# A change to a kernel

A Trainium2 kernel in raw Bass. Each change is traced through the code before it is run; then its result is given, and at the end why.

## The inputs

The reference program's inputs, by name, type and shape:

~~~text
x: float32 [3125, 128]
src: int32 [100000]
dst: int32 [100000]
edge_attr_32: float32 [100000, 32]
edge_type_8: int32 [100000]
edge_weight: float32 [100000]
L0_gnn_weight: float32 [128, 128]
L0_gnn_bias: float32 [128]
L0_gnn_bn_gamma: float32 [128]
L0_gnn_bn_beta: float32 [128]
L1_gnn_weight: float32 [8, 128, 128]
L2_gnn_att: float32 [8, 32]
L3_gnn_Wq: float32 [128, 128]
L3_gnn_bq: float32 [128]
L3_gnn_Wk: float32 [128, 128]
L3_gnn_bk: float32 [128]
L3_gnn_Wv: float32 [128, 128]
L3_gnn_bv: float32 [128]
L3_gnn_We: float32 [32, 8]
L3_gnn_be: float32 [8]
L3_gnn_Wo: float32 [128, 128]
L3_gnn_bo: float32 [128]
~~~

## The kernel

This version passes the check below. Parts that the changes do not touch are left out, as marked.

~~~python
import concourse.bass as bass
from concourse import mybir
from contextlib import ExitStack
F32 = mybir.dt.float32
BF16 = mybir.dt.bfloat16
I32 = mybir.dt.int32
ALU = mybir.AluOpType
ACT = mybir.ActivationFunctionType
AXX = mybir.AxisListType.X
ENG = mybir.EngineType
P = 128
N = 3125
F = 128
E = 100000
EF = 32
NREL = 8
HEADS = 8
HD = F // HEADS
NB = -(-N // P)
NBX = NB + 1
NLAST = N - (NB - 1) * P
# ... lines 22 to 25 left out
REC = 16
# ... lines 27 to 29 left out
BODY = 16
# ... lines 31 to 37 left out
LN_EPS = 1e-5
# ... lines 39 to 53 left out
QUADS = SPAN // QUAD
# ... lines 55 to 71 left out
NQ_A = -(-(P_CUT * EC // P + NB) // QUAD)
NQ_B = NQ_FULL - NQ_A
STAGES = 2
SUM_LAG = 4
B_COL = 256
# ... lines 77 to 82 stand in the diff
N_FIRST = 1 + QUAD
N_CONSTS = 5 + 7 + 1 + 2 * HEADS
PLACES = P * TM
assert P_CUT * EC % P == 0 and HALVES_A % 2 == 0 and sorted(ORDER) == list(range(NQ_FULL)) and B_COL >= BODIES * 5
# ... lines 87 to 89 left out
def gnn(nc, a, out):
    ctx = ExitStack()
    with ctx:
# ... lines 93 to 110 left out
        X = sb("X", [P, NB, F])
# ... lines 112 to 123 left out
        ones = sb("ones", [P, P])
# ... lines 125 to 139 left out
        vecs = sb("vecs", [P, 7, F])
        hT = sb("hT", [P, 2, F])
        col = sb("col", [P, 8, NB])
        stats = sb("stats", [P, NB, 6])
# ... lines 144 to 155 left out
        some = sb("some", [NBX, 1])
# ... lines 157 to 165 left out
        bn = sb("bn", [P, 4, F])
# ... lines 167 to 169 left out
        banks = ctx.enter_context(nc.psum_tensor("banks", [P, 8, QUAD * P], F32))
        psA = banks[:, 0:4, :].rearrange("p b (a c) -> p (b a) c", c=256)
        psT = banks[:, 4:6, :].rearrange("p b (q c) -> p b q c", c=P)
        psG = banks[:, 6:8, :].rearrange("p b (q c) -> p b q c", c=P)
        block_sums = banks[:, 0:7, :].rearrange("p b (q c) -> p (b q) c", c=P)
# ... lines 175 to 180 left out
        H = work[:, 0:NB * F].rearrange("p (b f) -> p b f", f=F)
        H2 = work[:, NB * F:2 * NB * F].rearrange("p (b f) -> p b f", f=F)
# ... lines 183 to 240 left out
        rel_stage = work[:, NB * F:NB * F + TABS * NREL * F].rearrange("p (r w) -> p r w", r=TABS)
# ... lines 242 to 258 left out
        ident = ident_w[:, HEADS:HEADS + P]
# ... lines 260 to 272 left out
        def rep(ap, n):
            return ap.rearrange("p (o k) -> p o k", o=1).to_broadcast([ap.shape[0], n, ap.shape[1]])
        def blocks_of(engine, row, first, n, top=NB):
# ... lines 276 to 336 left out
        sums_done = sem("sums_done")
# ... lines 338 to 360 left out
        squared = sem("squared")
        ln_var = sem("ln_var")
        ln_sd = sem("ln_sd")
        ln_rs = sem("ln_rs")
        h_blk = sem("h_blk")
        h_rdy = sem("h_rdy")
        h_t = sem("h_t")
# ... lines 368 to 371 left out
        tab_out = [sem(f"tab_out{i}") for i in range(TABS)]
        msgs_done = sem("msgs_done")
        bn_in = sem("bn_in")
        bn_mm = sem("bn_mm")
        bn_var = sem("bn_var")
# ... lines 377 to 392 left out
        squares_at = {"bn": 0}
        tab_late = [len(range(i, NQ_B, TABS)) for i in range(TABS)]
        tab_1 = [len(range(i, NB, TABS)) + tab_late[i] for i in range(TABS)]
        tab_2 = [k + (i < 2) for i, k in enumerate(tab_1)]
        tab_at = {1: tab_1, 2: tab_2, 3: [k + (i < len(KV_PARTS)) for i, k in enumerate(tab_2)]}
        def attr_rounds(engine, start, stop, first, second, steps=range(ATT_STEPS)):
            def round_(g):
                for i in steps:
                    first(g, i)
# ... lines 402 to 404 left out
                round_(start)
            else:
                with engine.Fori(start, stop) as g:
                    round_(g)
# ... lines 409 to 419 stand in the diff
        def steps(body):
            for i in range(BODIES + 2):
                for k in range(4):
                    body(i, k, 4 * i + k, 0 < i <= BODIES)
        def field_out(copy, engine, i):
            engine.wait_ge(group_t, i + 1)
            k = min(P, T - (i // 4) * P)
            ts = slice((i // 4) * P, (i // 4) * P + k)
            ps = psT[:, i % 2, :, 0:k]
            if i % 4 == 0:
                ins = copy(fields[:, 0:4, ts], ps)
            elif i % 4 == 1:
                ins = copy(fields[:, 4, ts], ps[:, 0, :])
            else:
                h = 4 * (i % 4 - 2)
                ins = copy(sc_t[:, ts, h:h + 4].rearrange("p t h -> p h t"), ps)
            ins.then_inc(field_copy[i % 2], 1)
        def late_wait(engine, q):
            engine.wait_ge(tab_out[(q - NQ_A) % TABS], 16 * ((q - NQ_A) // TABS + 1))
        def halves_due(q):
            return HALVES_A * max(q - NQ_A - SUM_LAG, 0) // NQ_B
        def quad_made(engine, q):
            if q < NQ_A:
                engine.wait_ge(quad_rdy, q + 1)
            else:
                engine.wait_ge(stage_rdy, q - NQ_A + 1)
        def sum_set(q):
            return QUAD * (q % 2)
        def pout(b):
            return psA[:, 4 * (b % 2):4 * (b % 2) + 4, :].rearrange("p a b -> p (a b)")
        @block.sync
        def _(sp):
            def edge_rows(dst, name, done):
                for rows in (slice(0, EP16), slice(EP16, EP)):
                    sp.dma_start(dst[rows, :], a[name].rearrange("(p c) -> p c", c=EC)[rows, :]).then_inc(done, 16)
# ... lines 455 to 489 left out
            def load_half(first, h):
                sp.dma_start(msg_seq[:, h, :, :].rearrange("p s w -> p (s w)"),
                             msgs_p[:, bass.ds(first * MSG, HALF * MSG)]).then_inc(msg_in[h], 16)
# ... lines 493 to 515 left out
            for b in range(NB):
                sp.wait_ge(h_out, NB + b + 1)
                sp.wait_ge(h_out_act, b + 1)
                sp.dma_start(rel_table.rearrange("(n r) f -> n (r f)", r=NREL)[b * P:(b + 1) * P, :],
                             rel_stage[:, b % TABS, :]).then_inc(tab_out[b % TABS], 16)
            wait_rows(sp, 2, early[-1])
            wait_rows(sp, 2, late.start)
            sp.dma_start(gat_table.rearrange("(b p) w -> p b w", p=P)[:, :, 0:F], H).then_inc(tab_out[0], 16)
            sp.wait_ge(h_out, 3 * NB)
            sp.dma_start(gat_table.rearrange("(b p) w -> p b w", p=P)[:, :, F:F + HEADS],
                         H2[:, :, 0:HEADS]).then_inc(tab_out[1], 16)
            load_turned("2")
            b0 = 0
            for i, k in enumerate(KV_PARTS):
                sp.wait_ge(h_out, 3 * NB + b0 + k)
                sp.dma_start(kv_table[b0 * P:(b0 + k) * P, :].rearrange("(b p) w -> p b w", p=P),
                             kv_stage[:, b0:b0 + k, :]).then_inc(tab_out[i], 16)
# ... lines 533 to 541 left out
            sp.dma_start(out[(NB - 1) * P:N, :], X[0:NLAST, NB - 1, :]).then_inc(out_done, 16)
            sp.wait_ge(out_done, 48)
        @block.gpsimd
        def _(pool):
# ... lines 546 to 563 left out
            nc.gpsimd.memset(bn[:, :, :], 0.0).then_inc(row_zero, 1)
            pool.wait_ge(work_free, 1)
            pool.wait_ge(h_t, NB)
# ... lines 567 to 605 left out
            for first, top in ((P_CUT * EC // P, TM_A), (TM_A + (E - P_CUT * EC) // P, TM)):
                pool.dma_start(msgs.rearrange("(p t) w -> p t w", t=TM)[:, first:top, :],
                               rep(bn[:, :, :].rearrange("p a f -> p (a f)")[:, 0:MSG], top - first)).then_inc(tail_out, 16)
# ... lines 609 to 624 left out
            pool.wait_ge(bn_in, 1)
# ... lines 626 to 650 left out
        def _(act):
            act.dma_start(X[:, 0:NB - 1, :], a["x"][0:(NB - 1) * P, :].rearrange("(b p) f -> p b f", p=P))\
                .then_inc(x_in, 16)
            act.wait_ge(pads_set, 2)
            for rows in (slice(0, NLAST16), slice(NLAST16, NLAST)):
                act.dma_start(X[rows, NB - 1, :], a["x"][(NB - 1) * P:N, :][rows, :]).then_inc(x_in, 16)
# ... lines 657 to 660 left out
            def load(dst, src):
                act.dma_start(dst, src).then_inc(consts_in, 16)
            def load_consts():
                load(w_rel[:], a["L1_gnn_weight"].rearrange("r i o -> i r o"))
                for i, n in enumerate(("Wq", "Wk", "Wv")):
                    load(wqkv[:, i, :], a["L3_gnn_" + n])
                load(wo[:], a["L3_gnn_Wo"])
                for i, n in enumerate(("L0_gnn_bias", "L0_gnn_bn_gamma", "L0_gnn_bn_beta",
                                       "L3_gnn_bq", "L3_gnn_bk", "L3_gnn_bv", "L3_gnn_bo")):
                    load(vecs[:, i, :], a[n].rearrange("(o n) -> o n", o=1).to_broadcast([P, F]))
# ... lines 671 to 674 left out
                             a["L2_gnn_att"][h, HD * i:HD * (i + 1)].rearrange("(n o) -> n o", o=1))
            def squares(at):
                for i in range(2):
                    act.wait_ge(centred, at + i + 1)
# ... lines 679 to 690 stand in the diff
                act.wait_ge(h_t, n * NB + b + 1)
                nc.scalar.activation(hT[:, b % 2, :], psT[:, b % 2, 0, :], ACT.Copy).then_inc(h_t_sb, 1)
            def soft_out(n, ex):
                ph = f"{n}"
                def apart(q):
                    if q >= QUADS:
                        act.wait_ge(agg, at_agg[ph] + QUAD * (q + 1 - QUADS))
                    for t in range(QUAD * q, QUAD * q + QUAD):
                        ins = nc.scalar.activation(span_oh[:, q % QUADS, t % QUAD, :], iota[:, :], ACT.Abs,
                                                   bias=dst_local[:, t:t + 1], scale=-1.0)
                    ins.then_inc(apart_rdy, 1)
                def together(q):
                    act.wait_ge(apart_rdy, (n - 1) * NQ_FULL + q + 1)
                    nc.scalar.activation(span_oh[:, q % QUADS, :, :], span_oh[:, q % QUADS, :, :], ACT.Relu,
                                         bias=ones[:, 0:1], scale=-1.0).then_inc(oh_rdy, 1)
                def body(i, k, q, linking):
                    done = at_chunk[ph] + i
                    if linking and k == 3:
                        act.wait_ge(diff_turned, done)
                        nc.scalar.activation(ex((i - 1) % CHUNKS),
                                             link_bank[:, 64:64 + P].rearrange("p (t h) -> p t h", h=HEADS),
                                             ACT.Exp, scale=-1.0).then_inc(ex_rdy, 1)
# ... lines 713 to 716 left out
                    if k == 1 and i > 1 and 4 * (i - 2) + 2 < NQ_FULL:
# ... lines 718 to 721 left out
                        nc.scalar.activation(ex_bank.rearrange("p (t h) -> p t h", h=HEADS),
                                             ex((i - 2) % CHUNKS)[:, 2 * QUAD:BODY, :], ACT.Copy)\
                            .then_inc(ex_copied, 1)
                    if linking and k == 2:
                        act.wait_ge(diff_rdy, done)
                        nc.scalar.activation(rescale[:, 1:2], rescale[:, 0:1], ACT.Exp, scale=-1.0)\
# ... lines 728 to 737 left out
            for b in range(NB):
# ... lines 739 to 741 left out
                nc.scalar.activation(nodes[:, b, :], pout(b)[:, 0:F], ACT.Copy).then_inc(h_out, 1)
            act.wait_ge(work_zero, 1)
            def attr_out(g, i):
# ... lines 745 to 747 left out
                nc.scalar.activation(onehot_t[:, i % 2, :, 0:EP], psT[:, i % 2, :, 0:EP], ACT.Copy)\
                    .then_inc(attr_t_sb, 1)
            def biases_out(g, i):
                act.wait_ge(attr_mm, g * ATT_STEPS + (i + 1))
                nc.scalar.activation(recs[0:EP, bass.ds(g * (ATT_STEPS * ATT) + i * ATT, ATT), EE_:EE_ + HEADS],
                                     psG[0:EP, i % 2, 0, :].rearrange("p (c h) -> p c h", h=HEADS), ACT.Copy)\
# ... lines 754 to 759 left out
            for q in range(NQ_FULL):
# ... lines 761 to 764 left out
                nc.scalar.activation(onehot_tq[:, q % TURNED, :, :], ps_turn[q % DEEP], ACT.Copy).then_inc(oht_rdy, 1)
            for q in range(NQ_A, NQ_FULL):
                j, k = q - NQ_A, QUAD * (q % QUADS)
                act.wait_ge(stage_out[j % STAGES], 16 * (j // STAGES + 1))
                if j >= TABS:
                    act.wait_ge(tab_out[j % TABS], 16 * (j // TABS))
                act.wait_ge(quad_out[q % QUADS], 16 * QUAD * (q // QUADS))
                act.dma_start(msg_ring[:, k:k + QUAD, :].rearrange("p s w -> p (s w)"), late_msgs[j])\
                    .then_inc(tab_out[j % TABS], 16)
# ... lines 774 to 792 stand in the diff
                for t in range(QUAD * q, QUAD * q + QUAD):
                    ins = nc.scalar.activation(rel_oh[:, q % REL_BUFS, t % QUAD, :], iota[:, :], ACT.Abs,
                                               bias=dst_local[:, t:t + 1], scale=-1.0)
                ins.then_inc(apart_rdy, 1)
            def together(q):
                act.wait_ge(apart_rdy, q + 1)
                nc.scalar.activation(rel_oh[:, q % REL_BUFS, :, :], rel_oh[:, q % REL_BUFS, :, :], ACT.Relu,
                                     bias=ones[:, 0:1], scale=-1.0).then_inc(oh_rdy, 1)
            def copy_ids(m):
                act.wait_ge(ids_turned, m + 1)
                nc.scalar.activation(scan_id[m % 2], spare_bank.rearrange("p (j c) -> p j c", c=P), ACT.Copy).then_inc(ids_copied, 1)
# ... lines 804 to 811 left out
            std(3)
            for b in range(QUAD):
                norm(2, b)
            for b in range(0, NB, QUAD):
                k = min(QUAD, NB - b)
                for j in range(QUAD):
                    norm(2, b + QUAD + j)
                act.wait_ge(h_t, 2 * NB + b + k)
                nc.scalar.activation(h4T[:, b // QUAD % 2, 0:k, :], psT[:, b // QUAD % 2, 0:k, :], ACT.Copy)\
                    .then_inc(h_t_sb, k)
            soft_out(2, lambda c: gat_ring[:, BODY * c:BODY * (c + 1), F:F + HEADS])
            std(4)
            norm(3, 0)
            norm(3, 1)
            for b in range(NB):
                norm(3, b + 2)
# ... lines 828 to 831 left out
        @block.tensor
        def _(pe):
            def node_products(n, weights):
                def wait_block(b):
# ... lines 836 to 861 stand in the diff
                    wait_rows(pe, 2, b + k - 1)
                    for j in range(k):
                        ins = nc.tensor.transpose(psT[:, b // QUAD % 2, j, :], H[:, b + j, :], ident)
                    ins.then_inc(h_t, k)
                turn_four(0)
                for b in range(0, NB, QUAD):
# ... lines 868 to 873 left out
                    for j in range(k):
                        ins = nc.tensor.matmul(pout(b // QUAD)[:, 16 * j:16 * (j + 1)], h4T[:, b // QUAD % 2, j, :],
                                               att_blk[:], start=True, stop=True)
                    ins.then_inc(h_mm, k)
            def soft_pass(n, rows, width, sum_rows):
                ph = f"{n}"
                def fetch(q, blocks):
# ... lines 881 to 883 left out
                    for j in range(QUAD):
                        ins = nc.tensor.matmul(psG[:, q % 2, j, 0:width], oht_ring[r][:, j * P:(j + 1) * P], rows(blocks[j]),
                                               start=True, stop=True)
                    ins.then_inc(got, 1)
                def zero_sums(at, first):
                    for h in range(2):
                        ins = nc.tensor.matmul(sum_sets[:, at + 2 * h:at + 2 * h + 2, 0:F + HEADS], nil[:, 0:P],
                                               nil.rearrange("p (a w) -> p a w", a=2), start=first, stop=not first)
# ... lines 892 to 903 left out
                held = {"blocks": blocks_of(ENG.PE, 0, 0, BODY)}
                def body(i, k, q, linking):
                    done = at_chunk[ph] + i
                    if linking and k == 0:
                        pe.wait_ge(quad_rdy, at_quad[ph] + min(q, NQ_FULL))
                        pe.wait_ge(diff_rdy, done - 1)
                        nc.tensor.transpose(turn_bank[:, 0:P], sc_ring[:, (i - 1) % CHUNKS, :], ident).then_inc(sc_turned, 1)
                    if q + 1 < NQ_FULL:
                        if k == 3:
                            held["blocks"] = blocks_of(ENG.PE, 0, QUAD * (q + 1), BODY)
                        at = QUAD * ((k + 1) % 4)
                        fetch(q + 1, held["blocks"][at:at + QUAD])
                    if 0 <= q - 8 < NQ_FULL:
                        if k == 0:
                            held["places"] = blocks_of(ENG.PE, 64, QUAD * (q - 8), BODY, QUAD - 1)
                        sum_quad(q - 8, held["places"][QUAD * k:QUAD * k + QUAD])
# ... lines 920 to 925 left out
                    if linking and k == 1:
                        pe.wait_ge(carry_rdy, done)
                        for d in range(2):
                            ins = nc.tensor.matmul(link_bank[:, 32 + d:33 + d], carry_exp[:, d, :],
                                                   ones[0:HEADS, 0:1], start=True, stop=True)
                        ins.then_inc(carry_mm, 1)
                    if linking and k == 2:
                        pe.wait_ge(diff_rdy, done)
                        nc.tensor.transpose(link_bank[:, 64:64 + P], seg_a, ident).then_inc(diff_turned, 1)
                    if linking and k == 3:
                        pe.wait_ge(rescale_rdy, done)
                        pe.wait_ge(ex_rdy, done)
                        nc.tensor.matmul(link_bank[:, 192:192 + HEADS], turned, ident[0:HEADS, 0:HEADS],
# ... lines 939 to 946 stand in the diff
            pe.wait_ge(dve_consts, 1)
            pe.wait_ge(first_in, 16 * N_FIRST)
            node_products(0, [w0[:]])
            def attr_transposes(g, i):
                pe.wait_ge(attr_in[i % ATT_BUFS], g * 32 + 16 * (1 + i // ATT_BUFS))
                for j in range(QUAD):
                    ins = nc.tensor.transpose(
                        psT[:, i % 2, j, 0:EP],
                        attr[0:EP, i % ATT_BUFS, 4 * j:4 * j + 4, :].rearrange("p c f -> p (c f)"),
                        ident[0:EP, 0:EP])
                ins.then_inc(attr_t, 1)
            def bias_products(g, i):
                pe.wait_ge(attr_t_sb, g * ATT_STEPS + (i + 1))
                for j in range(QUAD):
                    k = QUAD * HEADS
                    ins = nc.tensor.matmul(psG[0:EP, i % 2, 0, k * j:k * (j + 1)], onehot_t[:, i % 2, j, 0:EP],
# ... lines 963 to 967 left out
            for i in range(2):
                nc.tensor.matmul(base_ps[0:NBX, 2, i:i + 1], cum[:, 0, i:i + NBX], ones[:, 0:1], start=True, stop=True)
                nc.tensor.matmul(base_ps[0:NBX, 2, 2 + 2 * i:4 + 2 * i], cum[:, 1, i:i + NBX], phase[:], start=True, stop=True)
            nc.tensor.matmul(base_ps[:, 1, 0:2], ones[:], vio[:, 2:4], start=True, stop=True).then_inc(base_mm, 1)
# ... lines 972 to 976 left out
            nc.tensor.matmul(base_ps[:, 0, 0:2 * NB].rearrange("p (a b) -> p a b", b=NB), ones[0:NBX, :],
                             diag[:, 0:2, 0:NB], start=False, stop=True)
            nc.tensor.matmul(base_ps[:, 1, 0:4 * NBX], ones[0:NBX, :],
# ... lines 980 to 1007 left out
            for i in range(4 * TC):
# ... lines 1009 to 1013 left out
                rows = group_rows[c].rearrange("p (e w) -> p e w", w=REC)
# ... lines 1015 to 1018 left out
            def turn(q):
# ... lines 1020 to 1022 left out
                for j in range(QUAD):
                    ins = nc.tensor.transpose(ps_turn[q % DEEP][:, j, :], onehot_q[:, q % HOTS, j, :], ident)
# ... lines 1025 to 1027 left out
            for i, q in enumerate(ORDER):
# ... lines 1029 to 1045 left out
            zero_blocks(True)
            for h in range(TM // HALF):
                if h % 2 == 0:
                    blocks = blocks_of(ENG.PE, 32, HALF * h, BODY) if h < HALVES_A else \
                        blocks_of(ENG.PE, 96, B_COL + HALF * (h - HALVES_A), BODY)
                pe.wait_ge(oh_rdy, at_oh["0b"] + h + 1)
                pe.wait_ge(msg_in[h % RING], 16 * (put_turned[h % RING] + h // RING + 1))
                for j in range(HALF):
                    ins = nc.tensor.matmul(block_sums[:, bass.ds(blocks[HALF * (h % 2) + j], 1), :],
# ... lines 1055 to 1071 stand in the diff
                pe.wait_ge(ids_wide, m + 1)
                pe.wait_ge(ids_copied, m)
                for j in range(min(QUAD, BODIES - QUAD * m)):
                    ins = nc.tensor.transpose(spare_bank[:, j * P:(j + 1) * P], scan_in[m % 2][:, j, :], ident)
                ins.then_inc(ids_turned, 1)
            def spread_ends(i):
                row, half = (0, 0, P - 1, P - 1, 0)[i], slice((i % 2) * (T // 2), (i % 2 + 1) * (T // 2))
# ... lines 1079 to 1081 left out
                nc.tensor.matmul(spare_bank[0:HEADS, 0:what.shape[1]], ident[:, row:row + 1].to_broadcast([P, HEADS]), what,
# ... lines 1083 to 1085 left out
            zero_blocks(True)
            for q in range(NQ_FULL):
# ... lines 1088 to 1095 left out
                for j in range(QUAD):
                    ins = nc.tensor.matmul(block_sums[:, bass.ds(blocks[QUAD * (q % QUAD) + j], 1), :],
# ... lines 1098 to 1100 left out
            zero_blocks(False).then_inc(sums_done, 1)
# ... lines 1102 to 1104 left out
            soft_pass(3, lambda r: nodes[:, bass.ds(r, 1), :], F, lambda s: kv_ring[:, s, F - HEADS:2 * F])
            node_products(4, [wo[:]])
        @block.vector
        def _(dve):
# ... lines 1109 to 1134 stand in the diff
                dve.wait_ge(h_mm, n * NB + b + 1)
                put(b, pout(b)).then_inc(h_out, 1)
            def soft_pass(n, f0, weights, score):
                ph, d0 = f"{n}", (F if f0 == 0 else 0)
                def segments(ch):
# ... lines 1140 to 1145 left out
                    V.tensor_tensor(ends_sel, rep(tile_sel[:], 2), bc(seg_b[:, ::P - 1], BODY), ALU.mult)\
                        .then_inc(ends_rdy, 1)
                def carries(ch):
# ... lines 1149 to 1158 left out
                    for d in range(2):
                        ins = V.tensor_tensor(carry_exp[:, d, :].rearrange("p (t h) -> p t h", h=HEADS),
                                              rep(ident[0:HEADS, 0:HEADS], BODY),
                                              bc(carry[:, d * (BODY + 1):d * (BODY + 1) + BODY], HEADS), ALU.mult)
                    ins.then_inc(carry_rdy, 1)
                def shifts(ch):
# ... lines 1165 to 1174 left out
                    if n == 2:
                        V.scalar_tensor_tensor(seg_a, seg_b, 0.0, turn_bank[:, 0:P], ALU.max, ALU.subtract)
                        V.scalar_tensor_tensor(rescale[:, 0:1], seg_b[0:HEADS, 0:1], 0.0, rescale[:, 2:3],
                                               ALU.max, ALU.subtract).then_inc(diff_rdy, 1)
# ... lines 1179 to 1190 left out
                def scale_first(ch, block):
# ... lines 1192 to 1194 left out
                    rows = acc[:, bass.ds(block, 1), f0:f0 + F].rearrange("p o (h d) -> p (o h) d", d=HD)
                    V.tensor_tensor(rows, rows, bc(by, HD), ALU.mult).then_inc(scaled, 1)
# ... lines 1197 to 1204 left out
                def weigh(i, k, q):
                    if 0 <= q - 8 < NQ_FULL:
                        dve.wait_ge(ex_rdy, at_chunk[ph] + i - 1)
                        rows, ex = weights(QUAD * ((q - 8) % QUADS))
# ... lines 1209 to 1211 left out
                        rows = rows.rearrange("p s (h d) -> p s h d", d=HD)
                        V.tensor_tensor(rows, rows, ex.rearrange("p s (h o) -> p s h o", o=1)
                                        .to_broadcast([P, QUAD, HEADS, HD]), ALU.mult).then_inc(wgt_rdy, 1)
                held = {}
# ... lines 1216 to 1238 left out
            def shares(eps_op, f0):
# ... lines 1240 to 1244 left out
                for i in range(2):
                    bs = nodes_part(i)
# ... lines 1247 to 1251 left out
                    if f0:
                        ins.then_inc(h_rdy, 1)
# ... lines 1254 to 1284 left out
            wait_rows(dve, 0, early[-1])
            V.tensor_tensor(X[:, :, :], X[:, :, :], H, ALU.add).then_inc(work_free, 1)
# ... lines 1287 to 1396 left out
            with dve.If(unsorted):
                dve.wait_ge(rec_out, 16)
                for n in range(2):
# ... lines 1400 to 1417 left out
                    V.tensor_tensor(totc[:], totc[:], tot[:], ALU.subtract).then_inc(so_tot, 1)
# ... lines 1419 to 1430 left out
            for m in range(3):
# ... lines 1432 to 1449 left out
                if m == 2:
                    ps = psA[:, 0:2, :].rearrange("p a b -> p (a b)")
# ... lines 1452 to 1455 left out
                for c in range(2):
                    ps = psA[:, 4 * m + 2 * c:4 * m + 2 * c + 2, :].rearrange("p a b -> p (a b)")[:, 0:T // 2]
# ... lines 1458 to 1465 left out
                for c in range(2):
                    ps = psA[64:96, 2 * c:2 * c + 2, :].rearrange("p a b -> p (a b)")[:, 0:T // 2]
# ... lines 1468 to 1515 left out
            for i, q in enumerate(ORDER):
# ... lines 1517 to 1519 left out
                if q < NQ_A:
                    to, made = msg_ring[:, QUAD * (q % QUADS):QUAD * (q % QUADS) + QUAD, :], quad_rdy
                    if q >= QUADS:
                        dve.wait_ge(quad_out[q % QUADS], 16 * QUAD * (q // QUADS))
                else:
                    j = q - NQ_A
                    to, made = stage[:, j % STAGES, :, :], stage_rdy
                    if j >= STAGES:
                        dve.wait_ge(stage_out[j % STAGES], 16 * (j // STAGES))
                V.tensor_tensor(to[:, :, 0:F], ps_got[i % DEEP],
                                bc(weight[:, QUAD * q:QUAD * q + QUAD], F), ALU.mult)
                V.tensor_copy(to[:, :, F], src_f[:, QUAD * q:QUAD * q + QUAD]).then_inc(made, 1)
            dve.wait_ge(tr_done, NQ_FULL)
            def prepare(h):
# ... lines 1534 to 1538 left out
                V.tensor_tensor(local, msg_seq[:, h % RING, :, F], low, ALU.subtract)\
                    .then_inc(src_sub, 1)
                dve.wait_ge(src_sub, h + 1)
                V.tensor_tensor(onehot[:, b, :, :], rep(iota[:, :], HALF), bc(local, P), ALU.is_equal).then_inc(oh_rdy, 1)
            dve.wait_ge(oh_rdy, at_oh["0b"])
            prepare(0)
            prepare(1)
            prepare(2)
            for h in range(AHEAD, TM // HALF):
                dve.wait_ge(agg, at_agg["0b"] + HALF * (h - AHEAD + 1))
# ... lines 1549 to 1556 stand in the diff
            for i in range(2):
# ... lines 1558 to 1563 stand in the diff
            V.reciprocal(bn[:, 3, :], bn[:, 2, :])
# ... lines 1565 to 1582 stand in the diff
                V.tensor_copy(scan_in[m % 2][:, 0:k, :].rearrange("p a (t h) -> p (a t) h", h=HEADS),
                              bc(dst_id[:, QUAD * BODY * m:BODY * (QUAD * m + k)], HEADS)).then_inc(ids_wide, 1)
            def compare_ids(m):
                k = min(QUAD, BODIES - QUAD * m)
                dve.wait_ge(ids_copied, m + 1)
# ... lines 1588 to 1591 left out
            def set_links():
# ... lines 1593 to 1603 left out
                for row, to in ((linked, links[0]), (firsts, links[1]), (lasts, links[2])):
                    V.tensor_scalar(to, row, -1.0, BIG, ALU.add, ALU.mult)
# ... lines 1606 to 1614 left out
            V.tensor_reduce(tile_sel[:], ident.rearrange("p (t h) -> p t h", h=HEADS), AXX, ALU.add)
            V.tensor_reduce(head_sel[:], ident.rearrange("p (t h) -> p h t", h=HEADS), AXX, ALU.add)
            drain()
            V.tensor_scalar(flags[:, 0:CE], flags[:, 0:CE], -BIG, None, ALU.mult)
            for i in range(5):
                to = ids_row[i // 2][:, (i % 2) * (T // 2):(i % 2 + 1) * (T // 2)] if i < 4 else first_local
                dve.wait_ge(tile_ends, i + 1)
                V.tensor_copy(to, spare_bank[0:HEADS, 0:to.shape[1]]).then_inc(ends_copied, 1)
            set_links()
            V.tensor_tensor(sc_t, sc_t, rep(be[:], T), ALU.add)
            dve.wait_ge(sums_done, 2)
            V.tensor_tensor(X[:, :, :], X[:, :, :], block_sums[:, 0:NB, :], ALU.add)
            drain()
            layernorm(3)
            for b in range(0, NB, QUAD):
                k = min(QUAD, NB - b)
                dve.wait_ge(h_mm, 2 * NB + b + k)
                ps = pout(b // QUAD)[:, 0:16 * k].rearrange("p (j w) -> p j w", w=16)
                V.tensor_copy(H2[:, b:b + k, 0:HEADS], ps[:, :, 0:HEADS])
                V.tensor_copy(s_dst[:, b:b + k, :], ps[:, :, HEADS:2 * HEADS]).then_inc(h_out, k)
            def gat_score(q, to):
                r = q % QUADS
                raw = raws[:, q % 2, :].rearrange("p (s h) -> p s h", h=HEADS)
                V.tensor_tensor(raw, psG[:, q % 2, :, 0:HEADS], gat_ring[:, QUAD * r:QUAD * r + QUAD, F:F + HEADS], ALU.add)\
                    .then_inc(sum_rdy, 1)
                dve.wait_ge(sum_rdy, q + 1)
                V.scalar_tensor_tensor(to, raws[:, q % 2, :], 0.2, raws[:, q % 2, :], ALU.mult, ALU.max)\
# ... lines 1642 to 1645 left out
            V.tensor_tensor(X[:, :, :], X[:, :, :], H, ALU.add)
            drain()
            layernorm(4)
            def kv_out(b, ps):
                V.tensor_tensor(nodes[:, b, :], ps[:, 0:F], vecs[:, 3, :], ALU.add)
                return V.tensor_tensor(kv_stage[:, b, :], ps[:, F:3 * F],
                                       vecs[:, 4:6, :].rearrange("p a f -> p (a f)"), ALU.add)
            for b in range(NB):
                block_out(3, b, kv_out)
            V.tensor_tensor(X[:, :, :], X[:, :, :], rep(vecs[:, 6, :], NB), ALU.add)
            def kv_score(q, to):
                r, raw = q % QUADS, raws[:, q % 2, :]
                V.tensor_tensor(prod.rearrange("p (s w) -> p s w", w=F), psG[:, q % 2, :, :],
                                kv_ring[:, QUAD * r:QUAD * r + QUAD, 0:F], ALU.mult).then_inc(prod_rdy, 1)
                dve.wait_ge(prod_rdy, q + 1)
                V.tensor_reduce(raw, prod.rearrange("p (s d) -> p s d", d=HD), AXX, ALU.add).then_inc(sum_rdy, 1)
                dve.wait_ge(sum_rdy, NQ_FULL + q + 1)
                V.scalar_tensor_tensor(to, raw, float(HD) ** -0.5, scores[:, QUAD * HEADS * q:QUAD * HEADS * (q + 1)],
# ... lines 1664 to 1685 left out
~~~

## The check

Each version is built for the chip and then run in the instruction-level simulator with its race detector on. The run must end, and the outputs must be finite and agree with the reference within bounds. A version can fail by a data race, a semaphore race, a deadlock, NaN or inf, wrong values, a read of memory that it has not written, or a refusal by the build. The simulator fills memory that was never written with NaN and refuses most reads of bytes that still belong to an earlier tile.

## Change 1, to the kernel above

~~~diff
--- before.py
+++ after.py
@@ -77,6 +77,8 @@
 ORDER = [q for a in range(NQ_A) for q in ([a] if a % 4 < 3 or a // 4 >= NQ_B else [a, NQ_A + a // 4])]
 TAIL = NQ_FULL - 8
 TABS = 9
+REL_PARTS = (slice(0, 5), slice(5, 13), slice(13, NB))
+REL_ACT = 640
 KV_PARTS = (7, 7, 6, 4, 1)
 SET_AT = 4
 END_AT = SET_AT + 4 * SETS + 4
@@ -409,11 +411,16 @@
         def nodes_part(i):
             return slice(0, NB // 2) if i == 0 else slice(NB // 2, NB)
         early, late = range(NB // 2), slice(NB // 2, NB)
+        rows_by_act = [NB // 2, NB, NB // 2, NB // 2]
+        at_blk = [sum(rows_by_act[:n]) for n in range(4)]
+        at_rdy = [sum(k < NB for k in rows_by_act[:n]) for n in range(5)]
+        ln_parts = [1, len(REL_PARTS), 1, 1]
+        at_ln = [sum(ln_parts[:n]) for n in range(4)]
         def wait_rows(engine, n, b):
-            if b in early:
-                engine.wait_ge(h_blk, n * len(early) + b + 1)
+            if b < rows_by_act[n]:
+                engine.wait_ge(h_blk, at_blk[n] + b + 1)
             else:
-                engine.wait_ge(h_rdy, n + 1)
+                engine.wait_ge(h_rdy, at_rdy[n] + 1)
         def wait_if(engine, semaphore, value):
             if not (isinstance(value, int) and value == 0):
                 engine.wait_ge(semaphore, value)
@@ -679,12 +686,19 @@
                     nc.scalar.activation(H2[:, nodes_part(i), :], H[:, nodes_part(i), :], ACT.Square)\
                         .then_inc(squared, 1)
             def std(n):
-                act.wait_ge(ln_var, n)
+                act.wait_ge(ln_var, at_ln[n - 1] + 1)
                 nc.scalar.activation(col[:, 4, :], col[:, 3, :], ACT.Sqrt).then_inc(ln_sd, 1)
+            def part_rows(n, i, bs, to):
+                act.wait_ge(ln_var, at_ln[n] + i + 1)
+                nc.scalar.activation(col[:, 4, bs], col[:, 3, bs], ACT.Sqrt).then_inc(ln_sd, 1)
+                act.wait_ge(ln_rs, at_ln[n] + i + 1)
+                return [lambda b=b: nc.scalar.activation(to(b), X[:, b, :], ACT.Relu, bias=col[:, 6, b:b + 1],
+                                                         scale=col[:, 5, b:b + 1]).then_inc(h_blk, 1)
+                        for b in range(bs.start, bs.stop)]
             def norm(n, b):
                 if b in early:
                     if b == 0:
-                        act.wait_ge(ln_rs, n + 1)
+                        act.wait_ge(ln_rs, at_ln[n] + 1)
                     nc.scalar.activation(H[:, b, :], X[:, b, :], ACT.Relu, bias=col[:, 6, b:b + 1],
                                          scale=col[:, 5, b:b + 1]).then_inc(h_blk, 1)
             def transpose_out(n, b):
@@ -774,19 +788,33 @@
             squares(squares_at["bn"])
             act.wait_ge(bn_var, 1)
             nc.scalar.activation(bn[:, 2, :], bn[:, 1, :], ACT.Sqrt).then_inc(bn_sd, 1)
-            std(2)
-            norm(1, 0)
-            norm(1, 1)
+            part_starts = [p.start for p in REL_PARTS]
+            held = {"rows": []}
+            def norm_next():
+                if not held["rows"] and part_starts:
+                    i = len(REL_PARTS) - len(part_starts)
+                    part_starts.pop(0)
+                    held["rows"] = part_rows(1, i, REL_PARTS[i], lambda b: H[:, b, :])
+                if held["rows"]:
+                    held["rows"].pop(0)()
+            norm_next()
+            norm_next()
             transpose_out(1, 0)
             for b in range(NB):
-                norm(1, b + 2)
-                if b + 1 < NB:
+                new_part = b + 1 in [p.start for p in REL_PARTS]
+                if b + 2 not in [p.start for p in REL_PARTS]:
+                    norm_next()
+                    if new_part:
+                        norm_next()
+                if b + 1 < NB and not new_part:
                     transpose_out(1, b + 1)
                 act.wait_ge(h_mm, NB + b + 1)
                 if b >= TABS:
                     act.wait_ge(tab_out[b % TABS], 16 * (b // TABS + tab_late[b % TABS]))
-                nc.scalar.activation(rel_stage[:, b % TABS, 0:512], pout(b)[:, 0:512], ACT.Copy)\
+                nc.scalar.activation(rel_stage[:, b % TABS, 0:REL_ACT], pout(b)[:, 0:REL_ACT], ACT.Copy)\
                     .then_inc(h_out_act, 1)
+                if new_part:
+                    transpose_out(1, b + 1)
             def apart(q):
                 if q >= REL_BUFS:
                     act.wait_ge(agg, at_agg["1"] + QUAD * (q - REL_BUFS + 1))
@@ -836,26 +864,31 @@
                     if n < 4:
                         wait_rows(pe, n, b)
                     elif b == 0:
-                        pe.wait_ge(h_rdy, n + 1)
+                        pe.wait_ge(h_rdy, at_rdy[n] + 1)
                 wait_block(0)
                 nc.tensor.transpose(psT[:, 0, 0, :], H[:, 0, :], ident).then_inc(h_t, 1)
+                part_starts = [p.start for p in REL_PARTS] if n == 1 else []
+                def turn_next(b):
+                    wait_block(b + 1)
+                    nc.tensor.transpose(psT[:, (b + 1) % 2, 0, :], H[:, b + 1, :], ident).then_inc(h_t, 1)
                 for b in range(NB):
-                    if b + 1 < NB:
-                        wait_block(b + 1)
-                        nc.tensor.transpose(psT[:, (b + 1) % 2, 0, :], H[:, b + 1, :], ident).then_inc(h_t, 1)
+                    if b + 1 < NB and b + 1 not in part_starts:
+                        turn_next(b)
                     pe.wait_ge(h_t_sb, n * NB + b + 1)
                     if b >= 2:
                         pe.wait_ge(h_out, n * NB + b - 1)
                         if n == 1:
                             pe.wait_ge(h_out_act, b - 1)
                     if n == 4 and b + 2 == nodes_part(1).start:
-                        pe.wait_ge(h_rdy, n + 2)
+                        pe.wait_ge(h_rdy, at_rdy[n] + 2)
                     at = 0
                     for w in weights:
                         width = w.shape[1] * (w.shape[2] if len(w.shape) > 2 else 1)
                         ins = nc.tensor.matmul(pout(b)[:, at:at + width], hT[:, b % 2, :], w, start=True, stop=True)
                         at += width
                     ins.then_inc(h_mm, 1)
+                    if b + 1 in part_starts:
+                        turn_next(b)
             def head_products():
                 def turn_four(b):
                     k = min(QUAD, NB - b)
@@ -939,8 +972,8 @@
                                          start=True, stop=True).then_inc(rescale_turned, 1)
                 fetch(0, held["blocks"][0:QUAD])
                 steps(body)
-            def zero_blocks(first):
-                for i in range(7):
+            def zero_blocks(first, which=range(7)):
+                for i in which:
                     ins = nc.tensor.matmul(banks[:, i, :], nil[:, 0:P], rep(nil[:, 0:P], QUAD), start=first, stop=not first)
                 return ins
             pe.wait_ge(iota_set, 10)
@@ -1055,17 +1088,18 @@
                                            onehot[:, h % AHEAD, j, :], msg_seq[:, h % RING, j, 0:F],
                                            start=False, stop=False)
                 ins.then_inc(agg, HALF)
-            zero_blocks(False).then_inc(sums_done, 1)
+            zero_blocks(False, range(0, 3)).then_inc(sums_done, 1)
+            zero_blocks(False, range(3, 7)).then_inc(sums_done, 1)
             for i, src in enumerate((H, H2)):
-                if i == 0:
-                    pe.wait_ge(bn_in, 1)
-                for b in range(NB):
-                    if i == 1 and b in (0, nodes_part(1).start):
-                        pe.wait_ge(squared, squares_at["bn"] + (1 if b == 0 else 2))
-                    k = NLAST if b == NB - 1 else P
-                    ins = nc.tensor.matmul(psG[:, 0, 0, :], ones[0:k, :], src[0:k, b, :],
-                                           start=(b == 0), stop=(b == NB - 1))
-                ins.then_inc(bn_mm, 1)
+                some, every, folded = ((bn_in, 1), (bn_in, 2), (bn_in, 3)) if i == 0 else \
+                    ((squared, 1), (squared, 2), (bn_in, 4))
+                pe.wait_ge(*some)
+                for b in early:
+                    nc.tensor.matmul(psG[:, 0, 0, :], ones[:], src[:, b, :], start=(b == 0), stop=False)
+                pe.wait_ge(*every)
+                nc.tensor.matmul(psG[:, 0, 0, :], ones[0:NLAST, :], src[0:NLAST, NB - 1, :], start=False, stop=False)
+                pe.wait_ge(*folded)
+                nc.tensor.matmul(psG[:, 0, 0, :], ones[:], bn[:, 1 + i, :], start=False, stop=True).then_inc(bn_mm, 1)
             pe.wait_ge(consts_in, 16 * N_CONSTS)
             node_products(1, [w_rel[:, 0:4, :], w_rel[:, 4:8, :]])
             def turn_ids(m):
@@ -1109,26 +1143,32 @@
             V = nc.vector
             def drain():
                 dve.drain()
+            def row_stats(b0, b1):
+                for b in range(b0, b1):
+                    V.bn_stats(stats[:, b, :], X[:, b, :])
+            def row_vars(bs):
+                drain()
+                V.tensor_tensor(col[:, 0, bs], stats[:, bs, 1], stats[:, bs, 4], ALU.add)
+                V.tensor_tensor(col[:, 1, bs], stats[:, bs, 1], stats[:, bs, 4], ALU.subtract)
+                V.tensor_tensor(col[:, 2, bs], stats[:, bs, 2], stats[:, bs, 5], ALU.add)
+                drain()
+                V.tensor_tensor(col[:, 3, bs], col[:, 1, bs], col[:, 1, bs], ALU.mult)
+                V.tensor_scalar(col[:, 7, bs], col[:, 0, bs], 0.5, None, ALU.mult)
+                drain()
+                V.scalar_tensor_tensor(col[:, 2, bs], col[:, 3, bs], F / 4.0, col[:, 2, bs], ALU.mult, ALU.add)
+                drain()
+                V.tensor_scalar(col[:, 3, bs], col[:, 2, bs], 1.0 / F, LN_EPS, ALU.mult, ALU.add).then_inc(ln_var, 1)
+            def row_scales(count, bs):
+                dve.wait_ge(ln_sd, count)
+                V.reciprocal(col[:, 5, bs], col[:, 4, bs])
+                drain()
+                V.scalar_tensor_tensor(col[:, 6, bs], col[:, 7, bs], -1.0, col[:, 5, bs], ALU.mult, ALU.mult)\
+                    .then_inc(ln_rs, 1)
             def layernorm(n):
-                for b in range(NB):
-                    V.bn_stats(stats[:, b, :], X[:, b, :])
-                drain()
-                V.tensor_tensor(col[:, 0, :], stats[:, :, 1], stats[:, :, 4], ALU.add)
-                V.tensor_tensor(col[:, 1, :], stats[:, :, 1], stats[:, :, 4], ALU.subtract)
-                V.tensor_tensor(col[:, 2, :], stats[:, :, 2], stats[:, :, 5], ALU.add)
-                drain()
-                V.tensor_tensor(col[:, 3, :], col[:, 1, :], col[:, 1, :], ALU.mult)
-                V.tensor_scalar(col[:, 7, :], col[:, 0, :], 0.5, None, ALU.mult)
-                drain()
-                V.scalar_tensor_tensor(col[:, 2, :], col[:, 3, :], F / 4.0, col[:, 2, :], ALU.mult, ALU.add)
-                drain()
-                V.tensor_scalar(col[:, 3, :], col[:, 2, :], 1.0 / F, LN_EPS, ALU.mult, ALU.add).then_inc(ln_var, 1)
+                row_stats(0, NB)
+                row_vars(slice(0, NB))
                 V.tensor_tensor(H[:, late, :], X[:, late, :], bc(col[:, 7, late], F), ALU.subtract)
-                dve.wait_ge(ln_sd, n)
-                V.reciprocal(col[:, 5, :], col[:, 4, :])
-                drain()
-                V.scalar_tensor_tensor(col[:, 6, :], col[:, 7, :], -1.0, col[:, 5, :], ALU.mult, ALU.mult)\
-                    .then_inc(ln_rs, 1)
+                row_scales(at_ln[n - 1] + 1, slice(0, NB))
                 V.scalar_tensor_tensor(H[:, late, :], H[:, late, :], 0.0, bc(col[:, 5, late], F), ALU.max, ALU.mult)\
                     .then_inc(h_rdy, 1)
             def block_out(n, b, put):
@@ -1549,8 +1589,16 @@
                 prepare(h)
             dve.wait_ge(msgs_done, 1)
             V.tensor_scalar(idx_a[:, 0:T], src_f, float(NB * P - 1), None, ALU.min)
-            dve.wait_ge(sums_done, 1)
-            V.tensor_tensor(H, block_sums[:, 0:NB, :], rep(vecs[:, 0, :], NB), ALU.add).then_inc(bn_in, 1)
+            for i in range(2):
+                bs = nodes_part(i)
+                dve.wait_ge(sums_done, i + 1)
+                V.tensor_tensor(H[:, bs, :], block_sums[:, bs, :], rep(vecs[:, 0, :], bs.stop - bs.start), ALU.add)\
+                    .then_inc(bn_in, 1)
+            def fold(src, to):
+                V.tensor_reduce(to, src[:, late.start:NB - 1, :].rearrange("p b f -> p f b"), AXX, ALU.add)\
+                    .then_inc(bn_in, 1)
+            drain()
+            fold(H, bn[:, 1, :])
             dve.wait_ge(bn_mm, 1)
             V.tensor_scalar(bn[:, 0, :], psG[:, 0, 0, :], 1.0 / N, None, ALU.mult)
             drain()
@@ -1558,6 +1606,8 @@
                 bs = nodes_part(i)
                 V.tensor_tensor(H[:, bs, :], H[:, bs, :], rep(bn[:, 0, :], bs.stop - bs.start), ALU.subtract)\
                     .then_inc(centred, 1)
+            dve.wait_ge(squared, 2)
+            fold(H2, bn[:, 2, :])
             dve.wait_ge(bn_mm, 2)
             V.tensor_scalar(bn[:, 1, :], psG[:, 0, 0, :], 1.0 / N, LN_EPS, ALU.mult, ALU.add).then_inc(bn_var, 1)
             dve.wait_ge(bn_sd, 1)
@@ -1565,18 +1615,43 @@
             drain()
             V.tensor_tensor(bn[:, 3, :], bn[:, 3, :], vecs[:, 1, :], ALU.mult)
             drain()
-            V.tensor_tensor(H, H, rep(bn[:, 3, :], NB), ALU.mult)
-            drain()
-            V.tensor_tensor(H, H, rep(vecs[:, 2, :], NB), ALU.add)
-            drain()
-            V.scalar_tensor_tensor(X[:, :, :], H, 0.0, X[:, :, :], ALU.max, ALU.add)
-            drain()
-            layernorm(2)
             def rel_out(b, ps):
                 if b >= TABS:
                     dve.wait_ge(tab_out[b % TABS], 16 * (b // TABS + tab_late[b % TABS]))
-                return V.tensor_copy(rel_stage[:, b % TABS, 512:1024], ps[:, 512:1024])
-            for b in range(NB):
+                return V.tensor_copy(rel_stage[:, b % TABS, REL_ACT:1024], ps[:, REL_ACT:1024])
+            made = 0
+            for i, bs in enumerate(REL_PARTS):
+                n = bs.stop - bs.start
+                mid = bs.start + n // 2
+                V.tensor_tensor(H[:, bs, :], H[:, bs, :], rep(bn[:, 3, :], n), ALU.mult)
+                if i == 2:
+                    block_out(1, made, rel_out)
+                    made += 1
+                drain()
+                V.tensor_tensor(H[:, bs, :], H[:, bs, :], rep(vecs[:, 2, :], n), ALU.add)
+                if i:
+                    block_out(1, made, rel_out)
+                    made += 1
+                drain()
+                V.scalar_tensor_tensor(X[:, bs, :], H[:, bs, :], 0.0, X[:, bs, :], ALU.max, ALU.add)
+                if i:
+                    block_out(1, made, rel_out)
+                    made += 1
+                drain()
+                row_stats(bs.start, mid)
+                if i == 2:
+                    block_out(1, made, rel_out)
+                    made += 1
+                row_stats(mid, bs.stop)
+                if i:
+                    block_out(1, made, rel_out)
+                    made += 1
+                row_vars(bs)
+                if i:
+                    block_out(1, made, rel_out)
+                    made += 1
+                row_scales(at_ln[1] + i + 1, bs)
+            for b in range(made, NB):
                 block_out(1, b, rel_out)
             def widen(m):
                 k = min(QUAD, BODIES - QUAD * m)
~~~

### Trace

1. Hunks in order.
 - Constants: REL_PARTS = (0:5, 5:13, 13:25), REL_ACT = 640. NB = 25, NLAST = 53.
 - Offsets: rows_by_act, at_blk, at_rdy, at_ln; wait_rows now uses the first three on h_blk and h_rdy.
 - ACT std, part_rows, norm: ln_var, ln_sd, ln_rs, col, H.
 - ACT layer-1 loop: norm_next, moved transpose_out, copy of 0:640 of pout(b).
 - PE node_products: turn_next moved at part starts, h_rdy targets.
 - PE zero_blocks takes a bank list.
 - PE batch-norm sums: sums_done twice, bn_in 1 to 4, squared 1 and 2, psG bank, bn rows 1 and 2.
 - DVE layernorm split into row_stats, row_vars, row_scales.
 - DVE bn_in halves, fold into bn[:, 1] and bn[:, 2].
 - DVE layer-1 parts with interleaved block_out, rel_out from column 640.

2. Offsets: do the totals match? rows_by_act = [12, 25, 12, 12], so at_blk = [0, 12, 37, 49] and at_rdy = [0, 1, 1, 2, 3]; ln_parts gives at_ln = [0, 1, 4, 5]. The two printed layernorm calls, n = 3 and 4, raise h_rdy to 2 and 3 after the first layer's 1, and the layer-1 parts raise none. wait_rows for n = 2 wants 2, for n = 3 wants 3. shares then gives 4 and 5, and node_products(4) wants at_rdy[4] + 1 = 4 and + 2 = 5. These agree. h_blk: 12, then 25 more (37), then 49, then 61; wait_rows(sp, 2, 11) wants 37 + 12 = 49. Agrees.

3. ln semaphores: std(3) waits ln_var 5, layernorm(3) waits ln_sd 4 + 1 = 5; the parts use 2, 3, 4; std(4) uses 6. Each is incremented once per part or layer. `act.wait_ge(ln_rs, at_ln[n] + 1)` for n = 2 is 5, and the increment of layernorm(3) is the fifth. Closed.

4. ACT order in layer 1. Before the loop, rows 0 and 1 are made. Trips b = 0, 1, 2 make rows 2, 3, 4; b = 3 skips because b + 2 = 5 is a part start; b = 4 makes 5 and 6 and defers transpose_out(5) until after the copy of block 4. b = 11 skips, b = 12 makes 13 and 14. At the end the list is empty and norm_next does nothing. Rows made total 25.

5. Could DVE, ACT and PE close a cycle? Part 1 on DVE calls block_out after the add, the relu, the second row_stats and row_vars: blocks 0 to 3. These need h_mm for block 3, which needs row 4, in part 0. ACT waits for ln_var 3 only at b = 4, after block 3's copy. Part 2 calls block_out six times: blocks 4 to 9, all with rows from parts 0 and 1. ACT reaches part 2's Sqrt at b = 12, after its copy of block 11; PE's block 11 wants `h_out` NB + 10, which is blocks 0 to 9 done by DVE. That is exactly met, and row_vars(2) has already raised ln_var to 4 before block 9's copy. At part starts PE turns block b + 1 after block b's matmul and ACT defers likewise. No cycle shows.

6. sums_done halves. block_sums has four 128-column blocks per bank over banks 0 to 6. nodes_part(0) is blocks 0 to 11, banks 0 to 2, matching `zero_blocks(False, range(0, 3))`. nodes_part(1) is blocks 12 to 24, banks 3 to 6. All agg matmuls precede both increments on PE, and the Trainium skill's TensorE page says matmuls start and complete in program order. The DVE reads start after the right closing matmuls.

7. What does PE write once bn_in reaches 1? `psG = banks[:, 6:8, :]` gives psG[:, 0, 0, :] = bank 6, columns 0 to 127. block_sums is `banks[:, 0:7, :]` as "(b q)", so block 24 = 4 * 6 + 0 is also bank 6, columns 0 to 127. The bytes are identical.
 DVE order: i = 0 reads blocks 0 to 11 and raises bn_in to 1; i = 1 waits sums_done 2 and reads `block_sums[:, bs, :]` with bs = 12:25, block 24 included, raising bn_in to 2 at completion.
 PE order: sums_done 1, sums_done 2, `pe.wait_ge(*some)` with (bn_in, 1), then for b in early `nc.tensor.matmul(psG[:, 0, 0, :], ones[:], src[:, b, :], start=(b == 0), ...)`. Only after twelve of these comes `pe.wait_ge(*every)` with (bn_in, 2).
 So the first matmul, with start=True, overwrites block 24 while DVE's second add may be reading it or be yet to read it. Is there another wait between? None is printed from the zero_blocks lines to the matmul, and that stretch is printed whole. The old code waited bn_in 1 when it meant all 25 blocks were read; now it means 12. The race stands. Whether the values suffer depends on timing: block 24 comes last in the second add, so its read would plausibly land after some matmuls. Even a lucky timing leaves the accesses unordered.

8. bn rows: fold(H, bn[:, 1, :]) follows drain() and reads blocks 12 to 23; PE reads it after bn_in 3. Block 24 is added with 53 rows, early with 12 blocks; 12 + 12 + 1 = 25. The rewrite of bn[:, 1] follows bn_mm 2, after PE read it. fold(H2, bn[:, 2, :]) waits squared 2 and PE waits bn_in 4; ACT's write of bn[:, 2] comes after bn_var. Ordered.
 `pool.wait_ge(bn_in, 1)` now passes a half earlier; the lines after it are left out, so nothing is claimed from it.

9. REL_ACT = 640: pout(b) spans two banks of 512. ACT reads 0:640, so columns 512:640 fall in the second bank, while DVE reads 640:1024 of that same bank; for b below TABS both wait only for h_mm NB + b + 1. The Trainium skill's PSUM page says two engines reading one bank and quadrant at once collide, reads against reads included. The old split at 512 kept them in separate banks. This is a second conflict of the same class, later in time; whether the simulator reports read against read is not shown.

10. Parts on DVE: the mult, add and relu on H[:, bs] are separated by drain(); ACT writes H[:, b] only after ln_rs of that part, so after DVE's last use of H[:, bs]. Next part's DVE work touches other blocks. Closed.

11. Weighing: counts and part order hold. The earliest fault is step 7: the bank-6 write ordered only after the first-half add, against the DVE read of block 24 in the same bytes, unordered on every schedule. Step 9 comes later and is of the same kind. Wrong values could follow, but the race detector should speak first. The forecast is a data race on PSUM bank 6.

Verdict before the run: it fails with a data race (chance of passing: 4 in 100).

### Result

The version failed with a data race.

~~~text
PsumBankConflict: PSUM bank conflict (core 0): PE WRITE(banks) and the earlier DVE READ(banks) both use PSUM bank 6, partitions 0-31, and nothing orders them: the earlier instruction is DVE instruction #1144 and engine PE is only synchronized with DVE instructions through #1143.
Prior Instruction I-85077 : DVE TensorTensor wait:S[sums_done]>=2 out=[dt.float32@work_set+1536:[[13056, 128], [1, 1664]]] in=[dt.float32@banks_set+1536:[[4096, 128], [1, 1664]], dt.float32@vecs_set:[[896, 128], [0, 13], [1, 128]]] op=AluOpType.add  update:S[bn_in]++1
Current Instruction I-36792 :  PE Matmult wait:S[bn_in]>=1 out=[dt.float32@banks_set+3072:[[4096, 128], [1, 128]]] in=[dt.float32@work_set:[[13056, 128], [1, 128]], dt.float32@ones_set:[[128, 128], [1, 128]]] start_tensor_calc=True stop_tensor_calc=False tile_size=(128, 128) tile_position=(0, 0) 
~~~

## Trying a fix

Step 7: PE I-36792 writes `banks_set+3072`, bank 6, after `bn_in>=1`; DVE #1144 (I-85077) reads 13 blocks from `+1536`. Bank 0 is read only by #1143, which that wait covers, so both sums move there. Step 9's shared-bank slip is mended by `REL_ACT = 512`.

~~~diff
--- before.py
+++ after.py
@@ -79,5 +79,5 @@
 TABS = 9
 REL_PARTS = (slice(0, 5), slice(5, 13), slice(13, NB))
-REL_ACT = 640
+REL_ACT = 512
 KV_PARTS = (7, 7, 6, 4, 1)
 SET_AT = 4
@@ -1096,9 +1096,9 @@
                 pe.wait_ge(*some)
                 for b in early:
-                    nc.tensor.matmul(psG[:, 0, 0, :], ones[:], src[:, b, :], start=(b == 0), stop=False)
+                    nc.tensor.matmul(psA[:, 0, 0:P], ones[:], src[:, b, :], start=(b == 0), stop=False)
                 pe.wait_ge(*every)
-                nc.tensor.matmul(psG[:, 0, 0, :], ones[0:NLAST, :], src[0:NLAST, NB - 1, :], start=False, stop=False)
+                nc.tensor.matmul(psA[:, 0, 0:P], ones[0:NLAST, :], src[0:NLAST, NB - 1, :], start=False, stop=False)
                 pe.wait_ge(*folded)
-                nc.tensor.matmul(psG[:, 0, 0, :], ones[:], bn[:, 1 + i, :], start=False, stop=True).then_inc(bn_mm, 1)
+                nc.tensor.matmul(psA[:, 0, 0:P], ones[:], bn[:, 1 + i, :], start=False, stop=True).then_inc(bn_mm, 1)
             pe.wait_ge(consts_in, 16 * N_CONSTS)
             node_products(1, [w_rel[:, 0:4, :], w_rel[:, 4:8, :]])
@@ -1601,5 +1601,5 @@
             fold(H, bn[:, 1, :])
             dve.wait_ge(bn_mm, 1)
-            V.tensor_scalar(bn[:, 0, :], psG[:, 0, 0, :], 1.0 / N, None, ALU.mult)
+            V.tensor_scalar(bn[:, 0, :], psA[:, 0, 0:P], 1.0 / N, None, ALU.mult)
             drain()
             for i in range(2):
@@ -1610,5 +1610,5 @@
             fold(H2, bn[:, 2, :])
             dve.wait_ge(bn_mm, 2)
-            V.tensor_scalar(bn[:, 1, :], psG[:, 0, 0, :], 1.0 / N, LN_EPS, ALU.mult, ALU.add).then_inc(bn_var, 1)
+            V.tensor_scalar(bn[:, 1, :], psA[:, 0, 0:P], 1.0 / N, LN_EPS, ALU.mult, ALU.add).then_inc(bn_var, 1)
             dve.wait_ge(bn_sd, 1)
             V.reciprocal(bn[:, 3, :], bn[:, 2, :])
~~~

The first add reads banks 0 to 2 and the second banks 3 to 6, so the early matmuls in bank 0 meet no open read. The new risk is `pout(0)`, which reuses bank 0, but it follows the variance read through `bn_var`, the Sqrt, `ln_rs` and `h_blk`. No semaphore count moves. The 512 split puts ACT and DVE in separate banks. What remains is a fault hidden in left-out lines, such as those after `pool.wait_ge(bn_in, 1)`. Chance of passing: 84 in 100.

The patched version stopped with an error in the simulator.

~~~text
RuntimeError: Attempt to read from psum tensor banks but that data is in the middle of an accumulation group. 
~~~

### A second try, on top of the first

The first fault is gone: no bank conflict is named, and another fault that it likely hid now shows. The cut message gives neither instruction nor bank, so the place comes from the counts. The change raises `sums_done` twice for the first sums; the second `zero_blocks(False).then_inc(sums_done, 1)` therefore makes 3. Before `layernorm(3)`, DVE still waits `dve.wait_ge(sums_done, 2)`, already true, and adds `block_sums[:, 0:NB, :]` to X while PE's groups, opened by `zero_blocks(True)`, are open. Step 6 checked only the first two increments. The repair can supply a wait for 3; keeping the early increment preserves the halved adds. `pool.wait_ge(bn_in, 1)` has the same slip: 1 meant all 25 blocks and now means 12, so it becomes 2.

~~~diff
--- before.py
+++ after.py
@@ -630,5 +630,5 @@
             pool.sem_inc(msgs_done, 1)
             pool.sem_inc(reload_ok, 1)
-            pool.wait_ge(bn_in, 1)
+            pool.wait_ge(bn_in, 2)
             for i in range(TABS):
                 pool.wait_ge(tab_out[i], 16 * tab_at[1][i])
@@ -1698,5 +1698,5 @@
             set_links()
             V.tensor_tensor(sc_t, sc_t, rep(be[:], T), ALU.add)
-            dve.wait_ge(sums_done, 2)
+            dve.wait_ge(sums_done, 3)
             V.tensor_tensor(X[:, :, :], X[:, :, :], block_sums[:, 0:NB, :], ALU.add)
             drain()
~~~

PE raises `sums_done` to 3 only with the matmul that closes bank 6, and its earlier closing matmuls finish first, so the add finds every group closed. Nothing on PE before that increment needs this add, so no cycle is added. DVE raises `bn_in` to 2 without needing the Pool engine after its wait, given the printed order. The remaining risk is another stale count or an aliased buffer in left-out lines. Chance of passing: 88 in 100.

The patched version passed the check.

The run confirms that waiting for the third `sums_done` increment clears the error of the first try; the patched version was not run on a chip. The patch cures both faults. It gives up the 128 columns moved to ACT by `REL_ACT`. No run tested that hunk or the Pool hunk alone. The second try called Pool's wait the same slip, but its own diff shows that the next lines wait on `tab_out` for all 25 writes of `rel_table`. Those follow every `bn_in` increment of the batch norm, so the Pool hunk adds no needed order and delays nothing. The first try put what remained in left-out lines, yet the stale `dve.wait_ge(sums_done, 2)` was printed. Bank 7, which `block_sums` does not use, may be another place for the batch-norm sums, if no left-out line holds it then.

## Why change 1 failed

The rule is the checker's, printed in the message: two engines on one bank need an order between them. In the earlier kernel the single `bn_in` increment followed the read of all 25 blocks, so sharing bank 6 was safe.

The second fault has its own rule, the simulator's: a read of PSUM data in the middle of an accumulation group is refused. A wait for at least a count names no particular increment, and its count goes stale when an earlier increment is split. Before the change the second increment was the one that closed the later sums. Without it the add is also unordered against PE's matmuls on those banks, so on a chip it could collide with them or take unfinished sums.

A chip would be harmed by the first fault too. The Trainium skill's PSUM page says a TensorE write and a VectorE read of one bank and quadrant at once raise `PSUM_COLLISION` with wrong data. A matmul finishing first would also overwrite block 24's sums.

The trace in hindsight. The forecast of a data race on bank 6 was right, and step 7 decided it.

Step 11 is false in "counts and part order hold". `sums_done` rises twice at the batch norm and once later, while the add before `layernorm(3)` still waited for 2. No step tested that wait. The run of the first try stopped on a read inside an open accumulation group, and the patched version, which waits for 3, passed.

Step 9's second conflict, the 640 split sharing a bank, was never tested alone; the patched version sets `REL_ACT = 512`, so no run shows whether the simulator reports read against read.

Step 2's "shares then gives 4 and 5" leans on lines left out. Step 8 left Pool's earlier `bn_in` wait open; the `tab_out` waits after it, printed in the second try's diff, make it harmless.

To carry over. When one completion increment is split into parts, revisit every wait on that semaphore, later absolute counts included. For a wait that guarded reuse of a PSUM bank, check that the part it now names covers the last block held in that bank.
